# A change to a kernel

A Trainium2 kernel in Tile for eight cores. Each change is traced through the code before it is run; then its result is given, and at the end why.

## The inputs

From the reference program:

~~~python
kernel_name = 'mk_flamingo_gated_d1_seqx_r4_b3d528'
~~~

The reference program's inputs, by name, type and shape, before any split over the cores:

~~~text
x: bfloat16 [4, 512, 256]
ctx_1024: bfloat16 [4, 512, 256]
g_xattn: bfloat16 [1]
g_ffn: bfloat16 [1]
L0_xattn_W_kv: bfloat16 [256, 512]
L0_xattn_W_q: bfloat16 [256, 256]
L0_xattn_W_proj: bfloat16 [256, 256]
L0_xattn_b_proj: bfloat16 [256]
L0_ffn_gate_w: bfloat16 [8, 256]
L0_ffn_w_up: bfloat16 [8, 768, 256]
L0_ffn_w_down: bfloat16 [8, 256, 384]
L0_ffn_sg_gate: bfloat16 [384, 256]
L0_ffn_sg_up: bfloat16 [384, 256]
L0_ffn_sg_down: bfloat16 [256, 384]
~~~

## The kernel

This version passes the check below.

~~~python
import concourse.bass as bass
from concourse import bass_isa, mybir
from concourse.masks import make_identity
BF = mybir.dt.bfloat16
F32 = mybir.dt.float32
ALU = mybir.AluOpType
ACT = mybir.ActivationFunctionType
EPS = 1e-5
SUM_LO = 1e-25
SUM_HI = 1e30
CORES = ("core_a", "core_b", "hbm")
def input_shard_spec():
    return {
        "x": (("core_a", "core_b"), "hbm", None),
        "ctx_1024": (("core_a", "core_b"), None, None),
        "L0_ffn_w_up": (CORES, None, None),
        "L0_ffn_w_down": (CORES, None, None),
    }
def kernel(tc, ins, outs):
    with (
        tc.sbuf_pool(name="const", bufs=1) as cp,
        tc.sbuf_pool(name="work", bufs=2) as wp,
        tc.psum_pool(name="ps_s", bufs=2) as ps_s,
        tc.psum_pool(name="ps_acc", bufs=2) as ps_acc,
        tc.psum_pool(name="ps_w", bufs=2) as ps_w,
        tc.manual_schedule(engines={mybir.EngineType.PE, mybir.EngineType.Activation, mybir.EngineType.DVE, mybir.EngineType.Pool}),
    ):
        body(tc, ins, outs, cp, wp, ps_s, ps_acc, ps_w)
def body(tc, ins, outs, cp, wp, ps_s, ps_acc, ps_w):
    nc = tc.nc
    V, G, A, T, S = nc.vector, nc.gpsimd, nc.scalar, nc.tensor, nc.sync
    out = outs[0]
    n = 128
    def load(eng, shape, src, name):
        t = cp.tile(shape, BF, name=name)
        eng.dma_start(out=t[:], in_=src)
        return t
    x_src = ins["x"][0].rearrange("(t p) d -> p t d", p=128)
    ctx_src = ins["ctx_1024"][0].rearrange("(t p) d -> p t d", p=128)
    kv_src = ins["L0_xattn_W_kv"][:].rearrange("(t p) d -> p t d", p=128)
    x_sb = cp.tile([128, 2, 256], BF, name="x_sb")
    ctx_sb = cp.tile([128, 4, 256], BF, name="ctx_sb")
    wkv = cp.tile([128, 2, 512], BF, name="wkv")
    S.dma_start(out=x_sb[:, 0], in_=x_src[:, 0])
    A.dma_start(out=ctx_sb[:, 0:2], in_=ctx_src[:, 0:2])
    S.dma_start(out=wkv[:, :, 0:256], in_=kv_src[:, :, 0:256])
    A.dma_start(out=ctx_sb[:, 2:4], in_=ctx_src[:, 2:4])
    wq = load(S, [128, 2, 256], ins["L0_xattn_W_q"][:].rearrange("(t p) d -> p t d", p=128), "wq")
    S.dma_start(out=wkv[:, :, 256:512], in_=kv_src[:, :, 256:512])
    S.dma_start(out=x_sb[:, 1], in_=x_src[:, 1])
    up_e = load(S, [128, 6, 256], ins["L0_ffn_w_up"][0].rearrange("(t p) d -> p t d", p=128), "up_e")
    dn_e = load(S, [128, 2, 384], ins["L0_ffn_w_down"][0].rearrange("(t p) f -> p t f", p=128), "dn_e")
    gate_s = load(S, [128, 3, 256], ins["L0_ffn_sg_gate"][:].rearrange("(t p) d -> p t d", p=128), "gate_s")
    up_s = load(S, [128, 3, 256], ins["L0_ffn_sg_up"][:].rearrange("(t p) d -> p t d", p=128), "up_s")
    dn_s = load(S, [128, 2, 384], ins["L0_ffn_sg_down"][:].rearrange("(t p) f -> p t f", p=128), "dn_s")
    wp_sb = load(S, [128, 2, 256], ins["L0_xattn_W_proj"][:].rearrange("(t p) d -> p t d", p=128), "wp_sb")
    bp = load(S, [128, 256], ins["L0_xattn_b_proj"][:].partition_broadcast(128), "bp")
    xb = cp.tile([128, 2, 256], F32, name="xb")
    gw = cp.tile([128, 256], BF, name="gw")
    G.memset(gw[:], 0.0)
    S.dma_start(out=gw[0:8], in_=ins["L0_ffn_gate_w"][:])
    gg = cp.tile([128, 2], BF, name="gg")
    S.dma_start(out=gg[:, 0:1], in_=ins["g_xattn"][:].partition_broadcast(128))
    S.dma_start(out=gg[:, 1:2], in_=ins["g_ffn"][:].partition_broadcast(128))
    ident = cp.tile([128, 128], BF, name="ident")
    make_identity(nc, ident[:])
    nhalf = cp.tile([128, 2], F32, name="nhalf")
    G.memset(nhalf[:], -0.5)
    warm = cp.tile([128, 2], F32, name="warm")
    A.activation(out=warm[:], in_=nhalf[:], func=ACT.Exp)
    mask = cp.tile([128, 8], F32, name="mask")
    G.memset(mask[:], 1.0)
    G.affine_select(out=mask[:], in_=mask[:], compare_op=ALU.is_ge, fill=0.0, base=0, pattern=[[-16, 8]], channel_multiplier=1)
    G.affine_select(out=mask[:], in_=mask[:], compare_op=ALU.is_ge, fill=0.0, base=15, pattern=[[16, 8]], channel_multiplier=-1)
    maskb = cp.tile([128, 8], BF, name="maskb")
    G.tensor_copy(maskb[:], mask[:])
    zer = cp.tile([128, 512], BF, name="zer")
    V.memset(zer[:], 0.0)
    Vp = cp.tile([128, 4, 16, 32], BF, name="Vp")
    sf = cp.tile([128, 4, 512], F32, name="sf")
    pr = cp.tile([128, 4, 512], BF, name="pr")
    mx2 = cp.tile([128, 2, 512], F32, name="mx2")
    oT = cp.tile([128, 128], BF, name="oT")
    onesb = cp.tile([128, 128], BF, name="onesb")
    G.memset(onesb[:], 1.0)
    Va = cp.tile([128, 4, 16, 17], BF, name="Va")
    G.memset(Va[:, :, :, 16:17], 1.0)
    th = cp.tile([128, 2], F32, name="th")
    hth = cp.tile([128, 1], F32, name="hth")
    def rstd_of(mv, k):
        rs = wp.tile([128, 2], F32, name="rs")
        V.tensor_scalar(rs[:, 0:k], mv[:, 0:k, 1], EPS, None, ALU.add)
        G.tensor_tensor(rs[:, 0:k], rs[:, 0:k], nhalf[:, 0:k], ALU.pow)
        return rs
    xn = cp.tile([128, 2, 256], BF, name="xn")
    ln = {}
    def ln1a(t):
        st = wp.tile([128, 1, 6], F32, name="st")
        mv = wp.tile([128, 1, 2], F32, name="mv")
        V.bn_stats(st[:, 0], x_sb[:, t])
        V.bn_aggr(mv[:, 0], st[:, 0])
        ln[t] = mv, rstd_of(mv, 1)
    def ln1b(t):
        mv, rs1 = ln[t]
        V.tensor_scalar(xn[:, t], x_sb[:, t], mv[:, 0, 0:1], rs1[:, 0:1], ALU.subtract, ALU.mult)
    ctxT = cp.tile([128, 2, 512], BF, name="ctxT")
    def ctrans(kh):
        pt = ps_s.tile([128, 2, 2, 128], BF, name="pt", tag="s")
        for k in range(2):
            for c in range(2):
                T.transpose(pt[:, c, k], ctx_sb[:, 2 * kh + k, c * 128 : (c + 1) * 128], ident[:])
        A.copy(ctxT[:, :, kh * 256 : (kh + 1) * 256], pt[:].rearrange("p c k q -> p c (k q)"))
    xnT = cp.tile([128, 2, 256], BF, name="xnT")
    KT = cp.tile([128, 2, 512], BF, name="KT")
    QT = cp.tile([128, 2, 256], BF, name="QT")
    QTm = cp.tile([128, 2, 8, 256], BF, name="QTm")
    def kproj(g, lo, hi, eng):
        pk = ps_w.tile([128, 512], F32, name="pk", tag="w")
        for c in range(2):
            T.matmul(pk[:, lo:hi], lhsT=wkv[:, c, g * 128 : (g + 1) * 128], rhs=ctxT[:, c, lo:hi], start=c == 0, stop=c == 1)
        (A.copy if eng is A else V.tensor_copy)(KT[:, g, lo:hi], pk[:, lo:hi])
    def xtrans(t):
        pt = ps_w.tile([128, 2, 128], BF, name="pt", tag="w")
        for c in range(2):
            T.transpose(pt[:, c], xn[:, t, c * 128 : (c + 1) * 128], ident[:])
        V.tensor_copy(xnT[:, :, t * n : (t + 1) * n], pt[:])
    def qproj(g):
        pq = ps_acc.tile([128, n], F32, name="pq", tag="acc")
        for c in range(2):
            T.matmul(pq[:], lhsT=wq[:, c, g * 128 : (g + 1) * 128], rhs=xnT[:, c, 0:n], start=c == 0, stop=c == 1)
        return pq
    def qproj1():
        pq = ps_w.tile([128, 2, n], F32, name="pq1", tag="w")
        for g in range(2):
            for c in range(2):
                T.matmul(pq[:, g], lhsT=wq[:, c, g * 128 : (g + 1) * 128], rhs=xnT[:, c, n:], start=c == 0, stop=c == 1)
        V.tensor_copy(QT[:, :, n:], pq[:])
    def qmask(g, t, hq, eng, src=None):
        sl = slice(t * n, (t + 1) * n)
        src = QT[:, g, sl] if src is None else src[:]
        hs = slice(4 * hq, 4 * hq + 4)
        eng.tensor_tensor(QTm[:, g, hs, sl], src.unsqueeze(1).to_broadcast([128, 4, n]), maskb[:, hs].unsqueeze(2).to_broadcast([128, 4, n]), ALU.mult)
    def vproj(kk):
        pv = ps_w.tile([128, 2, 256], F32, name="pv", tag="w")
        for j in range(2):
            k = 2 * kk + j
            for c in range(2):
                T.matmul(pv[:, j], lhsT=ctxT[:, c, k * 128 : (k + 1) * 128], rhs=wkv[:, c, 256:512], start=c == 0, stop=c == 1)
        V.tensor_copy(Va[:, 2 * kk : 2 * kk + 2, :, 0:16], pv[:].rearrange("p j (h d) -> p j h d", d=16))
    pes = {}
    Os = [None, None]
    def sunit(ti, u, go=True):
        q, kh = divmod(u, 2)
        g, hq = divmod(q, 2)
        s = ps_s.tile([128, 2, 4, n], F32, name="s", tag="s")
        for j in range(2):
            k = 2 * kh + j
            T.matmul(s[:, j], lhsT=KT[:, g, k * 128 : (k + 1) * 128], rhs=QTm[:, g, 4 * hq : 4 * hq + 4, ti * n : (ti + 1) * n], start=True, stop=True)
        pes[ti, u] = s
        if go:
            eunit(ti, u)
    def eunit(ti, u):
        s = pes[ti, u]
        pe = wp.tile([128, 2, 4, n], BF, name="pe", bufs=8)
        A.activation(out=pe[:], in_=s[:], func=ACT.Exp, scale=0.25)
        pes[ti, u] = pe
    def pvunit(ti, q):
        if q == 0:
            Os[ti] = ps_acc.tile([128, 16, 17], F32, name="O", tag="acc")
        for hh in range(4):
            h = 4 * q + hh
            for k in range(4):
                T.matmul(Os[ti][:, h], lhsT=pes[ti, 2 * q + k // 2][:, k % 2, hh], rhs=Va[:, k, h], start=k == 0, stop=k == 3)
    mine = [cp.tile([128, 768], BF, name=f"mine{k}") for k in range(3)]
    wall = [cp.tile([128, 8, 768], BF, name=f"wall{k}") for k in range(3)]
    wsh = cp.tile([128, 3, 768], BF, name="wsh")
    ofin = [cp.tile([128, 256], BF, name=f"ofin{k}") for k in range(2)]
    oall = [cp.tile([128, 8, 256], BF, name=f"oall{k}") for k in range(2)]
    PIECES = [(0, 0, 128)] + [(1, lo, lo + 32) for lo in (0, 32, 64, 96)]
    gT = cp.tile([128, 2, 8], BF, name="gT")
    def wpiece(dst, gate, up, dn, ft, evac=True):
        pw = ps_w.tile([128, 6, 128], BF, name="pw", tag="w")
        for gu, src in ((0, gate), (1, up)):
            for c in range(2):
                T.transpose(pw[:, 2 * gu + c], src[:, ft, c * 128 : (c + 1) * 128], ident[:])
        for c in range(2):
            T.transpose(pw[:, 4 + c], dn[:, c, ft * 128 : (ft + 1) * 128], ident[:])
        if evac:
            V.tensor_copy(dst, pw[:].rearrange("p a b -> p (a b)"))
        return pw
    with tc.collective(
        replica_groups=[list(range(8))],
        shared_outs=[w[:] for w in wall] + [oall[k][lo:hi] for k, lo, hi in PIECES],
        sems=8,
    ) as cc:
        def own(ft):
            wpiece(mine[ft][:], up_e[:, 0:3], up_e[:, 3:6], dn_e, ft)
            inc = cc.remote_dma_broadcast_einops(wall[ft][:], mine[ft][:], remote_sem=cc.sems[ft], repeat="R p f -> S p R f")
            cc.wait_inc(cc.sems[ft], inc, acquire=[wall[ft][:]])
        def shared(ft, evac=True):
            return wpiece(wsh[:, ft], gate_s, up_s, dn_s, ft, evac)
        def shared_evac(ft, pw):
            V.tensor_copy(wsh[:, ft], pw[:].rearrange("p a b -> p (a b)"))
        def gates():
            pg = ps_w.tile([128, 2, 128], BF, name="pg", tag="w")
            for c in range(2):
                T.transpose(pg[:, c], gw[:, c * 128 : (c + 1) * 128], ident[:])
            V.tensor_copy(gT[:], pg[:, :, 0:8])
        x1s = [cp.tile([128, 256], F32, name=f"x1_{k}") for k in range(2)]
        xTs = [cp.tile([128, 2, n], BF, name=f"xT_{k}") for k in range(2)]
        accs = [cp.tile([128, 256], F32, name=f"acc_{k}") for k in range(2)]
        combs = [cp.tile([128, 8], F32, name=f"comb_{k}") for k in range(2)]
        tmp = {}
        def check(ti):
            sums = Os[ti][:, :, 16]
            cl = wp.tile([128, 16], F32, name="cl")
            V.tensor_scalar(cl[:], sums, SUM_LO, SUM_HI, ALU.max, ALU.min)
            bad = wp.tile([128, 16], BF, name="bad")
            V.tensor_tensor(bad[:], cl[:], sums, ALU.not_equal)
            tmp["bad", ti] = bad
        def flag(ti):
            pn = ps_w.tile([128, 16], F32, name="pn", tag="w")
            T.matmul(pn[:], lhsT=onesb[:], rhs=tmp["bad", ti][:], start=True, stop=True)
            fl = wp.tile([1, 1], mybir.dt.int32, name="fl")
            V.tensor_reduce(fl[:], pn[0:1, :], axis=mybir.AxisListType.X, op=ALU.max)
            tmp["fl", ti] = fl
        def guard(ti):
            reg = nc.values_load(tmp["fl", ti][0:1, 0:1], engines=[mybir.EngineType.PE, mybir.EngineType.Activation, mybir.EngineType.DVE, mybir.EngineType.Pool])
            with tc.If(reg != 0):
                exact(ti, tmp[ti])
        def exact(ti, On):
            ps = ps_w.tile([128, 512], F32, name="ps", tag="w")
            V.memset(Vp[:], 0.0)
            V.tensor_copy(Vp[:, :, :, 0:17], Va[:])
            for q in range(4):
                g, hq = divmod(q, 2)
                for k in range(4):
                    T.matmul(ps[:], lhsT=KT[:, g, k * 128 : (k + 1) * 128], rhs=QTm[:, g, 4 * hq : 4 * hq + 4, ti * n : (ti + 1) * n], start=True, stop=True)
                    V.tensor_copy(sf[:, k], ps[:])
                V.tensor_tensor(mx2[:], sf[:, 0:2], sf[:, 2:4], ALU.max)
                V.tensor_tensor(mx2[:, 0], mx2[:, 0], mx2[:, 1], ALU.max)
                G.partition_all_reduce(mx2[:, 1], mx2[:, 0], 128, bass_isa.ReduceOp.max)
                V.tensor_tensor(sf[:], sf[:], mx2[:, 1].unsqueeze(1).to_broadcast([128, 4, 512]), ALU.subtract)
                A.activation(out=sf[:], in_=sf[:], func=ACT.Tanh, scale=0.125)
                V.tensor_scalar(sf[:], sf[:], -1.0, 1.0, ALU.mult, ALU.add)
                V.reciprocal(sf[:], sf[:])
                V.tensor_scalar(pr[:], sf[:], 2.0, -1.0, ALU.mult, ALU.add)
                for k in range(4):
                    T.matmul(ps[:], lhsT=Vp[:, k, 4 * q : 4 * q + 4], rhs=pr[:, k], start=k == 0, stop=k == 3)
                for h in range(4):
                    V.tensor_copy(oT[32 * h : 32 * h + 32], ps[32 * h : 32 * h + 32, h * n : (h + 1) * n])
                pt = ps[:, 0:128].rearrange("p (h d) -> p h d", d=32)
                T.matmul(ps[:, 0:128], lhsT=oT[:], rhs=ident[:], start=True, stop=True)
                rx = wp.tile([128, 4, 1], F32, name="rx")
                V.reciprocal(rx[:], pt[:, :, 16:17])
                V.tensor_tensor(On[:, q * 64 : (q + 1) * 64].rearrange("p (h d) -> p h d", d=16), pt[:, :, 0:16], rx[:].to_broadcast([n, 4, 16]), ALU.mult)
        def mid1r(ti):
            rec = wp.tile([128, 16, 1], F32, name="rec")
            V.reciprocal(rec[:], Os[ti][:, :, 16:17])
            tmp[ti] = rec
        def mid1(ti):
            O = Os[ti]
            rec = tmp[ti]
            On = wp.tile([128, 256], BF, name="On")
            V.tensor_tensor(On[:].rearrange("p (h d) -> p h d", d=16), O[:, :, 0:16], rec[:].to_broadcast([n, 16, 16]), ALU.mult)
            tmp[ti] = On
        def copyT(ti, dst, src):
            (V.tensor_copy if ti == 0 else A.copy)(dst, src)
        def mid1b(ti):
            pt = ps_w.tile([128, 2, 128], BF, name="pt2", tag="w")
            for c in range(2):
                T.transpose(pt[:, c], tmp[ti][:, c * 128 : (c + 1) * 128], ident[:])
            OnT = wp.tile([128, 2, n], BF, name="OnT")
            copyT(ti, OnT[:], pt[:])
            tmp[ti] = OnT
        def mid2(ti):
            pp = ps_w.tile([128, 256], F32, name="pp", tag="w")
            for c in range(2):
                T.matmul(pp[:], lhsT=tmp[ti][:, c], rhs=wp_sb[:, c], start=c == 0, stop=c == 1)
            x1 = x1s[ti]
            V.scalar_tensor_tensor(x1[:], pp[:], th[:, 0:1], xb[:, ti], ALU.mult, ALU.add)
        def mid2s(ti):
            x1 = x1s[ti]
            st2 = wp.tile([128, 1, 6], F32, name="st2")
            mv2 = wp.tile([128, 1, 2], F32, name="mv2")
            V.bn_stats(st2[:, 0], x1[:])
            V.bn_aggr(mv2[:, 0], st2[:, 0])
            rs2 = rstd_of(mv2, 1)
            tmp[ti] = mv2, rs2
        def mid2b(ti):
            mv2, rs2 = tmp[ti]
            x1 = x1s[ti]
            xn2 = wp.tile([128, 256], BF, name="xn2")
            V.tensor_scalar(xn2[:], x1[:], mv2[:, 0, 0:1], rs2[:, 0:1], ALU.subtract, ALU.mult)
            tmp[ti] = xn2
        def mid3(ti):
            pt = ps_w.tile([128, 2, 128], BF, name="pt3", tag="w")
            for c in range(2):
                T.transpose(pt[:, c], tmp[ti][:, c * 128 : (c + 1) * 128], ident[:])
            V.tensor_copy(xTs[ti][:], pt[:])
        def mid4(ti):
            pl = ps_w.tile([128, 8], F32, name="pl", tag="w")
            for c in range(2):
                T.matmul(pl[:], lhsT=xTs[ti][:, c], rhs=gT[:, c], start=c == 0, stop=c == 1)
            m8 = wp.tile([128, 8], F32, name="m8")
            V.max(m8[:], pl[:])
            nb = wp.tile([128, 1], F32, name="nb")
            V.tensor_scalar(nb[:], m8[:, 0:1], m8[:, 1:2], -0.5, ALU.add, ALU.mult)
            sel = wp.tile([128, 8], F32, name="sel")
            V.tensor_scalar(sel[:], pl[:], m8[:, 1:2], hth[:], ALU.is_ge, ALU.mult)
            sg = wp.tile([128, 8], F32, name="sg")
            A.activation(out=sg[:], in_=pl[:], func=ACT.Tanh, bias=nb[:])
            tmp[ti] = sg, sel
        def mid4b(ti):
            sg, sel = tmp[ti]
            V.scalar_tensor_tensor(combs[ti][:], sg[:], 1.0, sel[:], ALU.add, ALU.mult)
        order = [(8, f) for f in range(3)] + [(e, f) for e in range(8) for f in range(3)]
        order[3:11] = [(0, 0), (0, 1), (1, 0), (1, 1), (0, 2), (1, 2), (2, 0), (2, 1)]
        Ys = {}
        pend = []
        def W(e, f):
            return wsh[:, f] if e == 8 else wall[f][:, e]
        def gu_mm(ti, us, big):
            ug = g_mm(ti, us, big)
            u_mm(ti, ug)
            return ug
        def g_mm(ti, us, big=True):
            m = 4 if big else 2
            gu = (ps_s if big else ps_w).tile([128, 2, m, n], F32, name="gu", tag="s" if big else "w")
            for ui, (e, f) in enumerate(us):
                w = W(e, f)
                for k in range(2):
                    T.matmul(gu[:, 0, ui], lhsT=w[:, k * 128 : (k + 1) * 128], rhs=xTs[ti][:, k], start=k == 0, stop=k == 1)
            return us, gu
        def u_mm(ti, ug):
            us, gu = ug
            for ui, (e, f) in enumerate(us):
                w = W(e, f)
                for k in range(2):
                    r = xTs[ti][:, k]
                    T.matmul(gu[:, 1, ui], lhsT=w[:, 256 + k * 128 : 256 + (k + 1) * 128], rhs=r, start=k == 0, stop=k == 1)
        def silu(ug):
            us, gu = ug
            nu = len(us)
            h1 = wp.tile([128, 4, n], F32, name="h1", bufs=3)
            A.activation(out=h1[:, :nu], in_=gu[:, 0, :nu], func=ACT.Silu)
            return us, gu, h1
        def mul(ug):
            us, gu, h1 = ug
            nu = len(us)
            hh = wp.tile([128, 4, n], BF, name="hh", bufs=4)
            V.tensor_tensor(hh[:, :nu], h1[:, :nu], gu[:, 1, :nu], ALU.mult)
            return us, hh
        def silu_t(ug):
            us, gu = ug
            nu = len(us)
            tt = wp.tile([128, 4, n], F32, name="tt")
            A.activation(out=tt[:, :nu], in_=gu[:, 0, :nu], func=ACT.Tanh, scale=0.5)
            return us, gu, tt
        def mul_t(ug):
            us, gu, tt = ug
            nu = len(us)
            hh = wp.tile([128, 4, n], BF, name="hh", bufs=4)
            h1 = wp.tile([128, 4, n], F32, name="h1", bufs=3)
            V.scalar_tensor_tensor(h1[:, :nu], tt[:, :nu], 1.0, gu[:, 0, :nu], ALU.add, ALU.mult)
            V.scalar_tensor_tensor(hh[:, :nu], h1[:, :nu], 0.5, gu[:, 1, :nu], ALU.mult, ALU.mult)
            return us, hh
        def y_unit(ti, uh):
            us, hh = uh
            for ui, (e, f) in enumerate(us):
                if f == 0:
                    odd = e in (1, 3, 5)
                    Ys[ti, e] = (ps_w if odd else ps_acc).tile([128, 256], F32, name="Y", tag="w" if odd else "acc")
                T.matmul(Ys[ti, e][:], lhsT=hh[:, ui], rhs=W(e, f)[:, 512:768], start=f == 0, stop=f == 2)
                if f == 2:
                    pend.append((ti, e))
        def flush():
            while pend:
                ti, e = pend.pop(0)
                base, w = (x1s[ti], th[:, 1:2]) if e == 8 else (accs[ti], combs[ti][:, e : e + 1])
                dst = ofin[ti] if e == 7 else accs[ti]
                V.scalar_tensor_tensor(dst[:], Ys[ti, e][:], w, base[:], ALU.mult, ALU.add)
        def fin(ti):
            dst = out.rearrange("b (h t) d -> t (b h) d", h=2)
            for j, (k, lo, hi) in enumerate(PIECES):
                if k == ti:
                    inc = cc.remote_dma_broadcast_einops(oall[k][lo:hi], ofin[k][lo:hi], remote_sem=cc.sems[3 + j], repeat="R p f -> S p R f")
                    cc.wait_inc(cc.sems[3 + j], inc, acquire=[oall[k][lo:hi]])
                    S.dma_start(out=dst[k * n + lo : k * n + hi], in_=oall[k][lo:hi])
        def spin(k):
            dm = ps_acc.tile([128, 512], F32, name="dm", tag="acc")
            for _ in range(k):
                T.matmul(dm[:], lhsT=zer[:, 0:128], rhs=zer[:], start=True, stop=True)
        spin(6)
        ln1a(0)
        ln1b(0)
        ctrans(0)
        ctrans(1)
        xtrans(0)
        kproj(0, 0, 256, A)
        pq = qproj(0)
        kproj(0, 256, 512, A)
        qmask(0, 0, 0, V, pq)
        pq1 = qproj(1)
        V.tensor_copy(QT[:, 1, 0:n], pq1[:])
        sunit(0, 0)
        qmask(0, 0, 1, V, pq)
        sunit(0, 1)
        ln1a(1)
        kproj(1, 0, 512, V)
        ln1b(1)
        qmask(1, 0, 0, G)
        qmask(1, 0, 1, G)
        sunit(0, 2)
        vproj(0)
        sunit(0, 3)
        vproj(1)
        xtrans(1)
        sunit(0, 4)
        sunit(0, 5)
        own(0)
        pvunit(0, 0)
        qproj1()
        sunit(0, 6)
        for g in range(2):
            for hq in range(2):
                qmask(g, 1, hq, V if g + hq == 0 else G)
        pvunit(0, 1)
        own(1)
        sunit(0, 7)
        A.activation(out=th[:], in_=gg[:], func=ACT.Tanh)
        G.tensor_scalar(hth[:], th[:, 1:2], 0.5, None, ALU.mult)
        for t in range(2):
            G.tensor_scalar(xb[:, t], bp[:], th[:, 0:1], None, ALU.mult)
            G.tensor_tensor(xb[:, t], xb[:, t], x_sb[:, t], ALU.add)
        gates()
        own(2)
        sunit(1, 0)
        pvunit(0, 2)
        sunit(1, 1)
        pvunit(0, 3)
        check(0)
        mid1r(0)
        sunit(1, 2)
        flag(0)
        mid1(0)
        p0 = shared(0, False)
        guard(0)
        mid1b(0)
        shared_evac(0, p0)
        sunit(1, 3)
        mid2(0)
        mid2s(0)
        pvunit(1, 0)
        sunit(1, 4)
        shared(1)
        sunit(1, 5)
        pvunit(1, 1)
        sunit(1, 6)
        mid2b(0)
        mid3(0)
        p2 = shared(2, False)
        mid4(0)
        shared_evac(2, p2)
        sunit(1, 7)
        pvunit(1, 2)
        mid4b(0)
        u0 = silu_t(gu_mm(0, order[0:3], True))
        groups = [order[i : i + 4] for i in range(3, 27, 4)]
        pvunit(1, 3)
        g0 = silu(gu_mm(0, groups[0], True))
        u0 = mul_t(u0)
        check(1)
        mid1r(1)
        mid1(1)
        g1 = silu(gu_mm(0, groups[1], True))
        y_unit(0, u0)
        h0 = mul(g0)
        flag(1)
        flush()
        y_unit(0, h0)
        g2 = silu(gu_mm(0, groups[2], True))
        guard(1)
        mid1b(1)
        h1 = mul(g1)
        y_unit(0, h1)
        g3 = silu(gu_mm(0, groups[3], True))
        h2 = mul(g2)
        flush()
        mid2(1)
        h3 = mul(g3)
        y_unit(0, h2)
        mid2s(1)
        g4 = silu(gu_mm(0, groups[4], True))
        flush()
        mid2b(1)
        h4 = mul(g4)
        y_unit(0, h3)
        g5 = silu(gu_mm(0, groups[5], True))
        mid3(1)
        flush()
        h5 = mul(g5)
        y_unit(0, h4)
        a = silu(gu_mm(1, order[0:3], True))
        flush()
        prev = mul(a)
        y_unit(0, h5)
        for i, us in enumerate(groups[:5]):
            g = silu(gu_mm(1, us, True))
            flush()
            if i == 0:
                fin(0)
            if i == 1:
                mid4(1)
            cur = mul(g)
            if i == 1:
                mid4b(1)
            y_unit(1, prev)
            prev = cur
        e0 = silu(gu_mm(1, order[23:26], True))
        flush()
        e0 = mul(e0)
        e1 = mul(silu(gu_mm(1, order[26:27], False)))
        y_unit(1, prev)
        flush()
        y_unit(1, e0)
        flush()
        y_unit(1, e1)
        flush()
        fin(1)
~~~

## The check

Each version is built for the chip and then run in the instruction-level simulator with its race detector on. The run must end, and the outputs must be finite and agree with the reference within bounds. A version can fail by a data race, a semaphore race, a deadlock, NaN or inf, wrong values, a read of memory that it has not written, or a refusal by the build. The simulator fills memory that was never written with NaN and refuses most reads of bytes that still belong to an earlier tile. Tile gives a tile its slot at its first write; tiles of one tag take their slots in the order in which the code first writes them, while other ready work may be reordered; a deadlock over slots is found when the kernel is built. The race detector takes semaphore waits and drains, with what follows from them, as order. Queue order serves between TensorE's matmuls and transposes, except in the row-tile case below; on another engine it does not order a compute instruction's write after an earlier compute instruction's read, whatever the distance. It also counts as data races, when nothing orders them, two engines on one PSUM bank and 32-partition quadrant, reads included; two matmuls from different row tiles of one tiling mode into one bank and quadrant; and two Pool instructions in which different Q7 cores both read or both write the same 16 partitions, the cores being counted from each operand's start partition. A wait on an engine's compute instruction covers its earlier compute instructions. Most reads of SBUF or PSUM bytes last written under another tensor's name are refused, padding included.

## Change 1, to the kernel above

~~~diff
--- before.py
+++ after.py
@@ -321,9 +321,9 @@
         def W(e, f):
             return wsh[:, f] if e == 8 else wall[f][:, e]
         def gu_mm(ti, us, big):
-            ug = g_mm(ti, us, big)
-            u_mm(ti, ug)
-            return ug
+            us, gu = g_mm(ti, us, big)
+            ums = u_mm(ti, (us, gu))
+            return us, gu, ums if big else []
         def g_mm(ti, us, big=True):
             m = 4 if big else 2
             gu = (ps_s if big else ps_w).tile([128, 2, m, n], F32, name="gu", tag="s" if big else "w")
@@ -334,16 +334,22 @@
             return us, gu
         def u_mm(ti, ug):
             us, gu = ug
+            ums = []
             for ui, (e, f) in enumerate(us):
                 w = W(e, f)
                 for k in range(2):
                     r = xTs[ti][:, k]
-                    T.matmul(gu[:, 1, ui], lhsT=w[:, 256 + k * 128 : 256 + (k + 1) * 128], rhs=r, start=k == 0, stop=k == 1)
+                    um = T.matmul(gu[:, 1, ui], lhsT=w[:, 256 + k * 128 : 256 + (k + 1) * 128], rhs=r, start=k == 0, stop=k == 1)
+                    ums.append(um)
+            return ums
+        def free_of(act, ums):
+            for um in ums:
+                tc.declare_no_dep(from_inst=act.ins, to_inst=um.ins, reason="the activation reads the gate half, the matmul writes the up half")
         def silu(ug):
-            us, gu = ug
+            us, gu, ums = ug
             nu = len(us)
             h1 = wp.tile([128, 4, n], F32, name="h1", bufs=3)
-            A.activation(out=h1[:, :nu], in_=gu[:, 0, :nu], func=ACT.Silu)
+            free_of(A.activation(out=h1[:, :nu], in_=gu[:, 0, :nu], func=ACT.Silu), ums)
             return us, gu, h1
         def mul(ug):
             us, gu, h1 = ug
@@ -352,10 +358,10 @@
             V.tensor_tensor(hh[:, :nu], h1[:, :nu], gu[:, 1, :nu], ALU.mult)
             return us, hh
         def silu_t(ug):
-            us, gu = ug
+            us, gu, ums = ug
             nu = len(us)
             tt = wp.tile([128, 4, n], F32, name="tt")
-            A.activation(out=tt[:, :nu], in_=gu[:, 0, :nu], func=ACT.Tanh, scale=0.5)
+            free_of(A.activation(out=tt[:, :nu], in_=gu[:, 0, :nu], func=ACT.Tanh, scale=0.5), ums)
             return us, gu, tt
         def mul_t(ug):
             us, gu, tt = ug
~~~

### Trace

1. Diff inventory.
   - `gu_mm` unpacks `g_mm`'s pair, keeps the list from `u_mm`, and returns three items, the third `ums if big else []`.
   - `u_mm` collects each up-half matmul in `ums` and returns it; operands are unchanged.
   - `free_of` is new: for each `um` it calls `tc.declare_no_dep(from_inst=act.ins, to_inst=um.ins, ...)`.
   - `silu` and `silu_t` unpack three items and pass their activation to `free_of`.
   - Touched memory: `gu` in tags "s" (pool `ps_s`) and "w" (pool `ps_w`), `h1`, `tt`. No shape, tag or index changes, and no engine instruction is added.

2. Python shapes of the tuples. `return us, gu, ums if big else []` parses as three items, with the conditional on the last. `silu_t(gu_mm(0, order[0:3], True))` receives three. Every `silu(gu_mm(...))` call receives three, `e1` with `False` included. `silu` still returns `us, gu, h1` for `mul`, and `silu_t` returns `us, gu, tt` for `mul_t`. `g_mm` still returns two, and its only caller unpacks two. The signatures agree.

3. Banks of the big tile: do gate and up halves share one? `gu` is `[128, 2, 4, 128]` F32, so one half holds 4 * 128 * 4 = 2048 bytes and the tile 4096. The Trainium skill's PSUM page gives 2 KiB per bank and 8 banks. Pool `ps_s` takes 2 slots of 4096 bytes, 4 banks; `ps_acc` and `ps_w` take 2 banks each, total 8. Slots are padded to whole banks, so index 0 is one bank and index 1 the next. The activation reads `gu[:, 0, :nu]`, in the first bank only; `u_mm` writes `gu[:, 1, ui]`, in the second only.

4. Could the activation now run beside an up matmul in a way that collides? For `order[0:3]`, nu = 3: the activation reads bytes 0..1535 of the first bank while matmuls write bytes 2048..3583. For a group of four it reads 0..2047 while writes cover 2048..4095. For `order[23:26]`, nu = 3 again. The same PSUM page states that a collision needs the same bank and quadrant, and that different banks run clean. No pair shares a bank.

5. The small tile. `e1` calls `gu_mm(1, order[26:27], False)`, with m = 2 and `[128, 2, 2, 128]` F32 = 2048 bytes, one bank for both halves. Here an activation beside the up matmuls would be a conflict. The third item is `[]`, so `free_of` loops zero times and the edge remains. That condition is what keeps this case ordered.

6. Does the activation still wait for the gate matmuls? The excluded pairs name only elements of `ums`, filled in `u_mm`. The matmuls into `gu[:, 0, ui]` in `g_mm` are not in the list. The activation still reads what they wrote, so Tile's read-after-write edge to the last of them stands, and TensorE matmuls complete in program order. Its input is complete.

7. Could an up matmul disturb the gate data by its start flag? `start=k == 0` on `gu[:, 1, ui]` clears written-bits in the bank holding the output, the second bank, and no data. The gate groups finished earlier in PE order. Inside one bank, groups open and close in turn (k = 0, 1 before the next ui), so a clear between groups meets no open accumulation. The data survives.

8. Does `mul` lose the order it had through the activation? V waits for `h1`, whose producer in the big tile waits for the gate matmuls. The activation may finish before `um`. `mul` reads `h1[:, :nu]` and `gu[:, 1, :nu]`, and the second operand is a direct read of what `um` wrote. Only pairs with the activation were declared free, so the V-to-PE edge remains in the dependency tracking. In the big tile the activation does not wait for `um`, so V's wait for `h1` does not cover it, and a PE wait orders V after it. The same holds for `mul_t`, whose second instruction reads `gu[:, 1, :nu]`. Order holds there.

9. Slot reuse: may a later tile overwrite the first bank while the activation reads? Tag "s" has two slots. Taking `g0`, `g1`, `g2` in turn: `g2` reuses `g0`'s slot, and its first matmul waits for the release of that tile, which depends on all accessors, the activation and `mul` among them. `h0 = mul(g0)` is issued before `g2`'s matmuls in the code, so there is no circular wait. For the last, `e0` against `groups[3]`, the `mul` of that group also precedes it. `u0` is released after `mul_t`, which precedes `g1`. The slot chain has no cycle, and no edges were added.

10. SBUF buffers: `h1` (3 slots), `tt` (2 slots) and `hh` (4 slots). The activation's write waits for earlier V readers of the reused slot, an edge between Act and V that is untouched. Later Act work such as `copyT(1, ...)` reads `pt2` from PE with its own edge, so it does not lean on any dropped wait.

11. The conditional blocks. `guard(0)` precedes all `gu_mm` calls; `guard(1)` stands between `g2`'s activation and `h1 = mul(g1)`. Every activation follows its `gu_mm` directly, so no declared pair straddles an `If`. `mul(g2)` after the block retains its data edges to PE and Act.

12. The call itself. Both handles come from instruction builders, and `act.ins` and `um.ins` name traced instructions; the call follows the activation's creation. The definition of `declare_no_dep` is not printed; its direction, activation as dependent and matmul as the earlier, agrees with its stated reason. Even if it did nothing, the older order would remain.

13. Weighing. No race, collision, stale read or cycle follows from the printed lines. The riskiest new access is the Act read of `gu[:, 0]` beside PE writes of `gu[:, 1]`; the 2048-byte half and `ums if big else []` close it. The forecast is a pass, the residual doubt being the builder's handling of the declaration.

Verdict before the run: it passes the check (chance of passing: 88 in 100).

### Result

The version passed the check.

## Why change 1 passed

A near version failed with a data race:

~~~text
concourse.bass_interp.WorkerRaceCondition: Worker process crashed during simulation: 1 (exit code 1), 2 (exit code 1), 3 (exit code 1), 4 (exit code 1), 5 (exit code 1), 6 (exit code 1), 7 (exit code 1), 8 (exit code 1)
[cut]
~~~

From that version to this one:

~~~diff
--- before.py
+++ after.py
@@ -323,5 +323,6 @@
         def gu_mm(ti, us, big):
             us, gu = g_mm(ti, us, big)
-            return us, gu, u_mm(ti, (us, gu))
+            ums = u_mm(ti, (us, gu))
+            return us, gu, ums if big else []
         def g_mm(ti, us, big=True):
             m = 4 if big else 2
~~~

The change tells Tile that the `Silu` or `Tanh` activation need not wait for the up-half matmuls. For the big tile `[128, 2, m, n]` with m = 4 in F32, each half is 4 * 128 * 4 = 2048 bytes, exactly one PSUM bank. The activation reads `gu[:, 0, :nu]` in one bank and the matmuls write `gu[:, 1, ui]` in the next, so without that wait no two engines meet in a bank.

It could break most easily in the small tile of `e1 = mul(silu(gu_mm(1, order[26:27], False)))`. There m = 2, each half is 1024 bytes, and both halves lie in one bank. `return us, gu, ums if big else []` hands `free_of` an empty list there, so the activation keeps its wait.

The near version returned `u_mm(ti, (us, gu))` for every tile, and it differs only in what this function hands to `free_of`. Its message reads `WorkerRaceCondition` and names no pair, but `big` is `False` in `e1`'s call alone, so the only pairs that the near version declares in addition are `e1`'s activation read and its two up matmuls, in one bank and its quadrants on two engines. The check's text counts that as a race, reads included; the PSUM page of the Trainium skill reports it as a hardware error, `PSUM_COLLISION`. `mul` still waits for the up matmuls through its own read of `gu[:, 1, :nu]`.

The trace in hindsight. The forecast was right. Step 5 decided it: it computed the one-bank small tile and found that `[]` keeps the edge; steps 3 and 4 settle the big tile.



Step 12 rested on `declare_no_dep`, whose definition is not printed. The two results together settle that it is accepted with these handles and that on the small tile it does remove order; they do not show whether the big tile had a wait to lose. The versions differ only in which pairs are declared, and the one that also declared the small tile's pair raced. Step 8's claim that `mul` keeps its own wait on the up matmuls fits the clean run.

To carry over. When a wait between an activation and matmuls on one PSUM tile is dropped because they touch different halves, compute the bytes of a half for every shape the helper builds: halves that share a 32-partition quadrant must lie in different 2 KiB banks, not merely at different addresses.
